# A change to a kernel

A Trainium2 kernel in raw Bass. Each change is traced through the code before it is run; then its result is given, and at the end why.

## The kernel

This version passes the check below. Parts that the changes do not touch are left out, as marked.

~~~python
from contextlib import ExitStack
import concourse.bass as bass
from concourse import mybir
ALU = mybir.AluOpType
ACT = mybir.ActivationFunctionType
AX = mybir.AxisListType
F32 = mybir.dt.float32
F32R = mybir.dt.float32r
P = 128
D = 128
S = 64
NB = P // S
# ... lines 13 to 17 left out
def wait_alone(engine, semaphore, value, passed):
    engine.wait_ge(semaphore, value)
    engine.sem_inc(passed, 1)
class Chain:
    def __init__(self, engine, semaphore, start, passed=None):
        self.engine, self.semaphore, self.start, self.passed, self.n = engine, semaphore, start, passed, 0
    def step(self, instruction, before_stats=False):
        self.n += 1
        instruction.then_inc(self.semaphore, 1)
        if before_stats:
            wait_alone(self.engine, self.semaphore, self.start + self.n, self.passed)
# ... lines 29 to 42 stand in the diff
    return ap.rearrange("(p o) -> p o", o=1)
class Split:
    def __init__(self, space, name, shape):
        self.high, self.low = (space.sb(f"{name}_{part}", shape, F32R) for part in ("high", "low"))
def split_matmul(pe, out, left, right, left_at, right_at):
    parts = ((left.high, right.high), (left.high, right.low), (left.low, right.high))
    for n, (a, b) in enumerate(parts):
        last = pe.matmul(out, left_at(a), right_at(b), start=(n == 0), stop=(n == len(parts) - 1))
    return last
def scatter_rows(pool, xn2, slot_of, sorted_x, scattered, g, first, last):
    for n in range(first, last):
        k, choice = n // 2, n % 2
# ... lines 55 to 61 stand in the diff
    G = NT // GT
# ... lines 63 to 69 stand in the diff
        b_l = m.sb("b_l", [P, D])
        wl_rows = m.sb("wl_rows", [P, 4 * D])
        wl_t = m.sb("wl_t", [P, 4, D])
        gate_w, gate_b = m.sb("gate_w", [P, 8]), m.sb("gate_b", [P, 8])
        q_rows = [m.sb(f"q_rows{i}", [P, GT, D]) for i in range(AHEAD)]
        stats = m.sb("stats", [P, GT, 6])
# ... lines 76 to 98 left out
        E = LG.shape[2]
        above, ties = m.sb("above", [P, GT * E, E]), m.sb("ties", [P, GT * E, E])
        before = m.sb("before", [P, E, E])
# ... lines 102 to 113 left out
        numbers, passed_ends = m.sb("numbers", [P, N_SORTED]), m.sb("passed_ends", [P, N_SORTED, E])
        owner, place = m.sb("owner", [P, N_SORTED]), m.sb("place", [P, N_SORTED])
        ps_w = [m.ps(f"ps_w{i}", [P, 512]) for i in range(BANKS)]
        warm = m.sb("warm", [P, 1])
        offsets_loaded, wl_loaded, gate_loaded = m.sem("offsets_loaded"), m.sem("wl_loaded"), m.sem("gate_loaded")
        w_loaded, shared_loaded, masks_set, zeros_set = m.sem("w_loaded"), m.sem("shared_loaded"), m.sem("masks_set"), m.sem("zeros_set")
        loaded = [m.sem(f"loaded{i}") for i in range(AHEAD)]
        full, wl_copied, order = m.sem("full"), m.sem("wl_copied"), m.sem("order")
        var1_ready, rstd1_ready, shift1_ready, cnorm_ready = (m.sem(n) for n in ("var1_ready", "rstd1_ready", "shift1_ready", "cnorm_ready"))
        var2_ready, rstd2_ready, xnorm_ready = m.sem("var2_ready"), m.sem("rstd2_ready"), m.sem("xnorm_ready")
        ct_ready, s_shifted, s_exp, smax_ready = m.sem("ct_ready"), m.sem("s_shifted"), m.sem("s_exp"), m.sem("smax_ready")
        a_ready, at_ready, c2q_ready, cc_ready, cq_ready = (m.sem(n) for n in ("a_ready", "at_ready", "c2q_ready", "cc_ready", "cq_ready"))
        b_shifted, b_exped, batt_ready, bcol_ready = m.sem("b_shifted"), m.sem("b_exped"), m.sem("batt_ready"), m.sem("bcol_ready")
        x_offset, z_added, xt_ready, logits_ready = m.sem("x_offset"), m.sem("z_added"), m.sem("xt_ready"), m.sem("logits_ready")
        h_ready, x_added = m.sem("h_ready"), m.sem("x_added")
        ws1_high, ws1_low, xn_high, xn_low = m.sem("ws1_high"), m.sem("ws1_low"), m.sem("xn_high"), m.sem("xn_low")
        route_constants, counts_ready, base_ready, slots_ready = (m.sem(n) for n in ("route_constants", "counts_ready", "base_ready", "slots_ready"))
        experts_loaded, cleared = m.sem("experts_loaded"), m.sem("cleared")
        totals_read, tails_ready, tails_filled = m.sem("totals_read"), m.sem("tails_ready"), m.sem("tails_filled")
        diff_ready, ratio_ready = m.sem("diff_ready"), m.sem("ratio_ready")
        scattered, ctx_stored = [m.sem(f"scattered{i}") for i in range(KEPT)], m.sem("ctx_stored")
        w1_all, w2_all = experts
# ... lines 136 to 182 left out
        USES = list(filled())
        NUMBER = {name: n for n, name in enumerate(USES)}
        def bank(*name):
            return ps_w[NUMBER[name] % BANKS]
        def full_at(*name):
            return NUMBER[name] + 1
        def read_by(kind, g, part=0):
            return {"wl": (wl_copied, 1), "ct": (ct_ready, 3 * g + 2), "qt": (ct_ready, 3 * g + 3), "gate": (logits_ready, g + 1),
                    "down": (x_added, 2 * g + part + 1), "s": (smax_ready, g + 1), "mrow": (b_shifted, g + 1), "z": (z_added, g + 1),
# ... lines 192 to 198 stand in the diff
                sp.dma_start(X[:, ds(GT * g, GT), :], x_dram[:, ds(GT * g, GT), :]).then_inc(loaded[g % AHEAD], 16)
                sp.dma_start(q_rows[g % AHEAD][:], q_dram[:, ds(GT * g, GT), :]).then_inc(loaded[g % AHEAD], 16)
            load(0)
            sp.dma_start(w_cq[:], column(T["L0_xattn_w_cq"])).then_inc(w_loaded, 16)
            sp.dma_start(w_q[:], column(T["L0_xattn_w_q"])).then_inc(w_loaded, 16)
# ... lines 204 to 217 left out
            for g in range(G):
                sp.wait_ge(ct_ready, 3 * g + 3)
                sp.dma_start(ctx_cols[g], q_t[:]).then_inc(ctx_stored, 16)
# ... lines 221 to 235 left out
            for t in range(E * REGION, sorted_x.shape[0] // SLOTS):
                sp.dma_start(sorted_x[t * SLOTS:(t + 1) * SLOTS, :].rearrange("(p a) d -> p (a d)", p=P), zeros[:]).then_inc(cleared, 16)
            sp.wait_ge(tails_ready, 1)
            for e in range(E):
                row = sp.value_load(tail_row[0:1, e:e + 1], min_val=e * REGION * SLOTS, max_val=((e + 1) * REGION - 1) * SLOTS)
                sp.dma_start(sorted_x[ds(row, SLOTS), :].rearrange("(p a) d -> p (a d)", p=P), zeros[:]).then_inc(tails_filled, 16)
            sp.wait_ge(tails_filled, 16 * E)
# ... lines 243 to 248 stand in the diff
            pool.wait_ge(masks_set, 1)
            pool.affine_select(out=ident[:], in_=ident[:], compare_op=ALU.not_equal, fill=1.0, base=0,
                               pattern=[[-1, P]], channel_multiplier=1).then_inc(masks_set, 1)
            pool.memset(minus_half[:], -0.5).then_inc(zeros_set, 1)
            pool.memset(a_diag[:], 0.0).then_inc(zeros_set, 1)
            pool.wait_ge(zeros_set, 2)
            def set_route_constants():
# ... lines 256 to 265 left out
                pool.iota(region_start[:], pattern=[[REGION * SLOTS, E]], base=-1, channel_multiplier=0,
                          allow_small_or_imprecise_dtypes=True).then_inc(route_constants, 1)
                pool.iota(limits[:], pattern=[[SLOTS, MAX_TILES]], base=0, channel_multiplier=0,
                          allow_small_or_imprecise_dtypes=True).then_inc(route_constants, 1)
                pool.iota(numbers[:], pattern=[[1, N_SORTED]], base=0, channel_multiplier=0,
                          allow_small_or_imprecise_dtypes=True).then_inc(route_constants, 1)
                pool.iota(region_row[:], pattern=[[REGION * SLOTS, E]], base=0, channel_multiplier=0,
# ... lines 273 to 285 left out
            def offset_x(g):
                pool.wait_ge(cnorm_ready, GT * (g + 1))
                x_g = X[:, GT * g:GT * (g + 1), :]
                pool.tensor_tensor(x_g, x_g, b_l[:].unsqueeze(1).to_broadcast([P, GT, D]), ALU.add).then_inc(x_offset, 1)
            def scatter(g, first, last):
                pool.wait_ge(xnorm_ready, GT * (g + 1))
                pool.wait_ge(slots_ready, g + 1)
                scatter_rows(pool, xn2[g % KEPT], slot_of, sorted_x, scattered[g % KEPT], g, first, last)
# ... lines 294 to 300 left out
            for t in range(TURNS):
# ... lines 302 to 323 left out
                        let_pass("up", c, SC - 1)
                    scatter(c, 3, GT)
                if c == G - 1:
                    scatter(c, GT, 2 * GT)
                if t + 2 < G:
# ... lines 329 to 334 stand in the diff
                if g >= 2:
                    act.wait_ge(full, full_at("c2q", g - 2, 1))
                act.wait_ge(shift1_ready, g + 1)
                for k in range(GT):
                    act.activation(c_rows[g % 2][:, k, :], X[:, GT * g + k, :], ACT.Identity, bias=shift1[g % 2][:, k:k + 1],
# ... lines 340 to 393 left out
            for t in range(TURNS):
# ... lines 395 to 415 left out
                    take_hidden(c, range(SC // 2, SC))
                if t == 0:
                    act.wait_ge(shared_loaded, 64)
                    act.copy(ws1_s.high[:], ws1[:]).then_inc(ws1_high, 1)
                if a is not None and b is not None:
# ... lines 421 to 426 stand in the diff
            def step(ins):
                state["order"] += 1
                ins.then_inc(order, 1)
                dve.wait_ge(order, state["order"])
            def x_row(g, k):
                return X[:, GT * g + k, :]
# ... lines 433 to 449 left out
            def logits(g):
                dve.wait_ge(full, full_at("gate", g))
                dve.tensor_tensor(LG[:, ds(GT * g, GT), :], bank("gate", g)[:, 0:GT * E].rearrange("p (k e) -> p k e", e=E),
                                  gate_b[:].unsqueeze(1).to_broadcast([P, GT, E]), ALU.add).then_inc(logits_ready, 1)
                dve.wait_ge(logits_ready, g + 1)
            def ranks(g):
                if g == 0:
                    dve.wait_ge(route_constants, 14)
                lg, rank = LG[:, ds(GT * g, GT), :], rank_all[:, ds(GT * g, GT), :]
# ... lines 459 to 466 left out
                step(dve.tensor_reduce(rank.rearrange("p t e -> p (t e)"), above[:], AX.X, ALU.add))
                step(dve.tensor_scalar(chosen[:].rearrange("p e t -> p t e"), rank, 2.0, None, ALU.is_lt))
                step(dve.tensor_reduce(counts[g % 2][:], chosen[:], AX.X, ALU.add))
# ... lines 470 to 472 left out
            def slots(g):
# ... lines 474 to 480 left out
                dve.tensor_tensor(picked_lg[:], picked[:, :, ks, :], LG[:, ks, :].unsqueeze(1).to_broadcast([P, 2, GT, E]), ALU.mult)
                step(dve.tensor_tensor(picked_run[:], picked[:, :, ks, :],
                                       running[:].rearrange("p e t -> p t e").unsqueeze(1).to_broadcast([P, 2, GT, E]), ALU.mult))
                dve.tensor_reduce(values[:, :, ks], picked_lg[:], AX.X, ALU.add)
                step(dve.tensor_reduce(slot[:, :, ks], picked_run[:], AX.X, ALU.add))
                dve.tensor_copy(slot_of[:, :, ks], slot[:, :, ks]).then_inc(slots_ready, 1)
            def place_tiles():
# ... lines 488 to 494 left out
                step(dve.tensor_reduce(tiles[:], more[:], AX.X, ALU.add))
                step(dve.tensor_tensor_scan(ends[:], ones[:, 0:E], tiles[:], 0.0, ALU.mult, ALU.add))
                step(dve.tensor_tensor(passed_ends[:], ends[:].unsqueeze(1).to_broadcast([P, N_SORTED, E]),
                                       numbers[:].unsqueeze(2).to_broadcast([P, N_SORTED, E]), ALU.is_le))
                step(dve.tensor_reduce(owner[:], passed_ends[:], AX.X, ALU.add))
                step(dve.tensor_scalar(expert_of[:], owner[:], float(E - 1), None, ALU.min))
                step(dve.tensor_scalar(spare[:], tiles[:], -1.0, float(REGION), ALU.mult, ALU.add))
                step(dve.tensor_tensor(passed_ends[:], passed_ends[:], spare[:].unsqueeze(1).to_broadcast([P, N_SORTED, E]), ALU.mult))
                step(dve.tensor_reduce(place[:], passed_ends[:], AX.X, ALU.add))
                step(dve.tensor_tensor(place[:], place[:], numbers[:], ALU.add))
                step(dve.tensor_copy(tile_of[:], place[:]))
            def place_rows():
                step(dve.tensor_tensor(moved[:], ends[:], tiles[:], ALU.subtract))
                step(dve.tensor_scalar(moved[:], moved[:], float(SLOTS), None, ALU.mult))
# ... lines 509 to 512 left out
                step(dve.tensor_reduce(y_move[:].rearrange("p c t -> p (c t)"), move, AX.X, ALU.add))
                step(dve.tensor_tensor(y_row[:], slot[:], y_move[:], ALU.add))
                step(dve.tensor_copy(y_row_of[:], y_row[:]))
            def compare_choices():
                dve.tensor_tensor(diff[:], values[:, 1, :], values[:, 0, :], ALU.subtract).then_inc(diff_ready, 1)
            def weigh_choices():
                dve.wait_ge(ratio_ready, 1)
                step(dve.tensor_scalar(den[:], ratio[:], 1.0, None, ALU.add))
                step(dve.reciprocal(w_first[:], den[:]))
                step(dve.tensor_tensor(w_second[:], w_first[:], ratio[:], ALU.mult))
# ... lines 523 to 527 left out
            def shift_scores(g):
# ... lines 529 to 533 left out
                step(dve.tensor_reduce(row_max[:], s_view, AX.X, ALU.max))
# ... lines 535 to 537 left out
            def shift_batches(g):
# ... lines 539 to 542 left out
                step(dve.tensor_reduce(bm[:], m_view, AX.X, ALU.max))
                dve.tensor_tensor(b_shift[:].rearrange("p (b c) -> p b c", c=S), m_view,
                                  bm[:].unsqueeze(2).to_broadcast([GT, NB, S]), ALU.subtract).then_inc(b_shifted, 1)
            def attention_weights(g):
                dve.wait_ge(s_exp, g + 1)
                step(dve.tensor_reduce(row_sum[:], weights[:], AX.X, ALU.add))
# ... lines 549 to 555 left out
            def batch_weights(g):
                dve.wait_ge(b_exped, g + 1)
                b_view = b_exp[:].rearrange("p (b c) -> p b c", c=S)
                step(dve.tensor_reduce(bsum[:], b_view, AX.X, ALU.add))
# ... lines 560 to 569 left out
            def add_z(g):
                dve.wait_ge(x_offset, g + 1)
                dve.wait_ge(full, full_at("z", g))
                x_g = X[:, ds(GT * g, GT), :]
# ... lines 574 to 593 left out
            def add_shared(g, half):
                dve.wait_ge(full, full_at("down", g, half))
                x_g = X[:, ds(GT * g + half * GT // 2, GT // 2), :]
# ... lines 597 to 620 left out
            step(dve.tensor_reduce(bias_sum[:], biases[:], AX.X, ALU.add))
            statistics1(1)
            dve.wait_ge(gate_loaded, 32)
            for t in range(TURNS):
# ... lines 625 to 651 left out
                    statistics1(t + 2)
                if b is not None:
                    normalise2(b)
                weighted(a)
                if t == 0:
# ... lines 657 to 662 stand in the diff
            def begin(*name):
                n = NUMBER[name]
                assert n == state["uses"], (name, n, state["uses"])
                state["uses"] += 1
                if n >= BANKS:
                    pe.wait_ge(*read_by(*USES[n - BANKS]))
                return ps_w[n % BANKS]
            def transpose_c_and_q(g):
                w = begin("ct", g)
                for k in range(GT):
                    pe.wait_ge(cnorm_ready, GT * g + k + 1)
                    last = pe.transpose(w[:, k * P:(k + 1) * P], c_rows[g % 2][:, k, :], ident[:])
# ... lines 675 to 677 left out
                for k in range(GT):
                    last = pe.transpose(w[:, k * P:(k + 1) * P], q_rows[g % AHEAD][:, k, :], ident[:])
# ... lines 680 to 695 left out
            def transpose_maxima(g):
                w = begin("mrow", g)
                pe.wait_ge(smax_ready, g + 1)
                pe.transpose(w[0:GT, 0:P], s_max[:], ident[:]).then_inc(full, 1)
            def transpose_weights(g):
                w = begin("at", g)
                pe.wait_ge(a_ready, NB * (g + 1))
                for k in range(GT):
                    last = pe.transpose(w[:, k * P:(k + 1) * P], a_diag[:, k, :], ident[:])
# ... lines 705 to 707 left out
                pe.transpose(w[:, 0:GT], b_att[:], ident[0:GT, 0:GT]).then_inc(full, 1)
# ... lines 709 to 737 left out
            def transpose_xn(g):
                w = begin("xt", g)
                for k in range(GT):
                    pe.wait_ge(xnorm_ready, GT * g + k + 1)
                    last = pe.transpose(w[:, k * P:(k + 1) * P], xn2[g % KEPT][:, k, :], ident[:])
# ... lines 743 to 795 left out
            for t in range(TURNS):
# ... lines 797 to 811 left out
                if t == 0:
                    pe.wait_ge(wl_loaded, 32)
                    w = begin("wl", 0)
                    for j in range(4):
                        last = pe.transpose(w[:, j * P:(j + 1) * P], wl_rows[:, j * D:(j + 1) * D], ident[:])
# ... lines 817 to 826 left out
                transpose_weights(a)
                if c is not None:
                    feed_up(c, range(SC // 2))
                attend(a)
                if c is not None:
# ... lines 832 to 837 stand in the diff
    c = batches_of(raw)
    act.copy(ctx_t.high[:, :, 0:NB, :], c)
    return act.copy(ctx_t.high[:, :, NB, :], c[:, :, 0, :])
def low_context(dve, ctx_t, raw):
# ... lines 842 to 848 stand in the diff
    W1 = w1_all.shape[2]
    DH = T["L1_xattn_wv"].shape[2]
# ... lines 851 to 865 stand in the diff
        xt_psum, xt_ready, w1_ready = m.sem("xt_psum"), m.sem("xt_ready"), m.sem("w1_ready")
        high_made, x_high = m.sem("high_made"), m.sem("x_high")
        h_psum, h_ready, y_psum, y_ready = m.sem("h_psum"), m.sem("h_ready"), m.sem("y_psum"), m.sem("y_ready")
        U = 4
        PEEL = 2 * U + N_SORTED % U
        TURNS = (N_SORTED - PEEL) // U
        warm = m.sb("warm", [P, 1])
        loading = [m.sb(f"loading{i}", [P, w.high.shape[1]]) for i, w in enumerate(layer1)]
        layer1_loaded, layer1_high, layer1_low = m.sem("layer1_loaded"), m.sem("layer1_high"), m.sem("layer1_low")
        ctx_loaded, ctx_high, ctx_low = m.sem("ctx_loaded"), m.sem("ctx_high"), m.sem("ctx_low")
        N_LOADS = 5
        x_dram = sorted_x.rearrange("(n k p) d -> n p k d", k=K, p=P)
        y_dram = sorted_y.rearrange("(n k p) d -> n p k d", k=K, p=P)
        def tiles(engine, body):
            for n in range(PEEL):
                body(0, n)
# ... lines 882 to 888 stand in the diff
                return sp.value_load(tile_of[0:1, ds(n, 1)], min_val=0, max_val=x_dram.shape[0] - 1)
            def load(i, c):
                t = tile_number(U * i + c)
# ... lines 892 to 897 stand in the diff
                    for w, name in zip(loading, ("wq", "wk")):
                        sp.dma_start(w[:], T[f"L1_xattn_{name}"].rearrange("d n h -> d (n h)")).then_inc(layer1_loaded, 16)
                    for parity in range(2):
                        sp.dma_start(loading[2][:].rearrange("d (a j h) -> d a j h", a=2, h=DH)[:, parity],
                                     T["L1_xattn_wv"].rearrange("d (j a) h -> d j a h", a=2)[:, :, parity, :]).then_inc(layer1_loaded, 16)
                    sp.dma_start(loading[3][:], T["L1_ffn_w1"]).then_inc(layer1_loaded, 16)
                    sp.dma_start(ctx_raw[:], ctx_cols[0]).then_inc(ctx_loaded, 16)
# ... lines 905 to 907 left out
        @block.gpsimd
        def _(pool):
            def store(i, c):
                n = U * i + c
                pool.wait_ge(y_ready, n + 1)
                pool.dma_start(y_dram[ds(n, 1)].rearrange("n p k d -> p (n k) d"), y_rows[c % RY][:]).then_inc(stored[c % RY], 16)
            tiles(pool, store)
            for q in range(RY):
                pool.wait_ge(stored[q], 16 * len([n for n in range(N_SORTED) if n % RY == q]))
        @block.vector
        def _(dve):
            def copy_w1(i, c):
                n = U * i + c
                if not (isinstance(n, int) and n < RW):
                    dve.wait_ge(y_ready, n - RW + 1)
                e = dve.value_load(expert_of[0:1, ds(n, 1)], min_val=0, max_val=E - 1)
                weights = w1_all[:, ds(e, 1), 0:HC * P].rearrange("p a b -> p (a b)")
                dve.tensor_copy(w1[c % RW].high[:], weights).then_inc(high_made, 1)
                dve.tensor_copy(biases[c % RW][:], w1_all[:, ds(e, 1), HC * P:].rearrange("p a b -> p (a b)"))
                dve.wait_ge(high_made, n + 1)
                dve.tensor_tensor(w1[c % RW].low[:], weights, w1[c % RW].high[:], ALU.subtract).then_inc(w1_ready, 1)
            def low_x(i, c):
                n = U * i + c
                dve.wait_ge(x_high, n + 1)
                dve.tensor_tensor(x_t[c % 2].low[:], ps_x[c % 2][:, 0:SLOTS], x_t[c % 2].high[:], ALU.subtract).then_inc(xt_ready, 1)
            def take_y(i, c):
                n = U * i + c
                dve.wait_ge(y_psum, n + 1)
                if not (isinstance(n, int) and n < RY):
                    dve.wait_ge(stored[c % RY], 16 * (i + c // RY))
                dve.tensor_tensor(y_rows[c % RY][:], ps_y[c % 2][:, 0:SLOTS].rearrange("p (k d) -> p k d", d=D),
                                  biases[c % RW][:, HC:].unsqueeze(1).to_broadcast([P, K, D]), ALU.add).then_inc(y_ready, 1)
# ... lines 940 to 948 stand in the diff
                    copy_w1(0, n + 3)
                low_x(0, n + 2)
                take_y(0, n)
                if 3 <= n < 3 + len(layer1):
                    low_layer1(n - 3)
                if n == 8:
                    dve.wait_ge(ctx_high, 1)
                    low_context(dve, ctx_t, ctx_raw).then_inc(ctx_low, 1)
            with dve.Fori(0, TURNS) as i:
                for c in range(U):
                    copy_w1(i, PEEL + c)
                    low_x(i, PEEL + c)
# ... lines 961 to 966 stand in the diff
                n = U * i + c
                act.wait_ge(xt_psum, n + 1)
                if not (isinstance(n, int) and n < 2):
                    act.wait_ge(h_psum, HC * (n - 1))
                act.copy(x_t[c % 2].high[:], ps_x[c % 2][:, 0:SLOTS]).then_inc(x_high, 1)
            def gelu(i, c):
                n = U * i + c
                if not (isinstance(n, int) and n < 2):
                    act.wait_ge(y_psum, n - 1)
                for j in range(HC):
# ... lines 977 to 982 stand in the diff
                take_x(0, n + 1)
                gelu(0, n)
                if n == 2:
                    act.wait_ge(layer1_loaded, 16 * N_LOADS)
                if 2 <= n < 2 + len(layer1):
                    act.copy(layer1[n - 2].high[:], loading[n - 2][:]).then_inc(layer1_high, 1)
                if n == 7:
                    act.wait_ge(ctx_loaded, 16)
                    high_context(act, ctx_t, ctx_raw).then_inc(ctx_high, 1)
# ... lines 992 to 996 left out
        @block.tensor
        def _(pe):
            def transposes(i, c):
# ... lines 1000 to 1003 left out
                for k in range(K):
                    last = pe.transpose(ps_x[c % 2][:, k * P:(k + 1) * P], x_rows[c % RX][:, k, :], ident[:])
                last.then_inc(xt_psum, 1)
            def up(i, c):
# ... lines 1008 to 1010 left out
                for j in range(HC):
                    if not (isinstance(n, int) and n == 0):
                        pe.wait_ge(h_ready, HC * (n - 1) + j + 1)
                    split_matmul(pe, ps_h[j][:, 0:SLOTS], w1[c % RW], x_t[c % 2], lambda w: w[:, j * P:(j + 1) * P],
                                 lambda x: x[:]).then_inc(h_psum, 1)
            def down(i, c):
                n = U * i + c
                e = pe.value_load(expert_of[0:1, ds(n, 1)], min_val=0, max_val=E - 1)
                pe.wait_ge(h_ready, HC * (n + 1))
                if not (isinstance(n, int) and n < 2):
                    pe.wait_ge(y_ready, n - 1)
                for k in range(K):
                    for j in range(HC):
# ... lines 1024 to 1029 stand in the diff
            for n in range(PEEL - 2):
                transposes(0, n + 2)
                up(0, n + 1)
                down(0, n)
            with pe.Fori(0, TURNS) as i:
                for c in range(U):
                    transposes(i, PEEL + c)
                    up(i, PEEL + c - 1)
                    down(i, PEEL + c - 2)
# ... lines 1039 to 1045 stand in the diff
    J = N_HEADS // 2
    H = T["L1_ffn_w1"].shape[1]
    HC = H // P
# ... lines 1049 to 1055 stand in the diff
        fb1, fb2 = m.sb("fb1", [P, HC]), m.sb("fb2", [P, D])
        mask = [m.sb(f"mask{i}", [P, GT, S]) for i in range(2)]
        xn_rows, xn4_rows = m.sb("xn_rows", [P, GT, D]), m.sb("xn4_rows", [P, GT, D])
        xn_t = Split(m, "xn_t", [P, GW])
        warm = m.sb("warm", [P, 1])
        stats, mv = m.sb("stats", [P, GT, 6]), m.sb("mv", [P, GT, 2])
# ... lines 1062 to 1074 left out
        ps_s = m.ps("ps_s", [P, 2, J * S])
        ps_w = [m.ps(f"ps_w{i}", [P, 512]) for i in range(BANKS)]
        w_loaded, half_set = m.sem("w_loaded"), m.sem("half_set")
        ctx_loaded, ctx_high, ctx_low = m.sem("ctx_loaded"), m.sem("ctx_high"), m.sem("ctx_low")
        mask_loaded = [m.sem(f"mask_loaded{i}") for i in range(2)]
        full, free = m.sem("full"), [m.sem(f"free{i}") for i in range(BANKS)]
        s_psum, s_taken, s_shifted, s_exp, probs_ready = (m.sem(n) for n in ("s_psum", "s_taken", "s_shifted", "s_exp", "probs_ready"))
        x_var, x_rstd, x_normed = m.sem("x_var"), m.sem("x_rstd"), m.sem("x_normed")
        var4_ready, rstd4_ready, xn4_ready = m.sem("var4_ready"), m.sem("rstd4_ready"), m.sem("xn4_ready")
        high_ready, order, pool_order = m.sem("high_ready"), m.sem("order"), m.sem("pool_order")
        gathered_0, added_0 = [m.sem(f"gathered_0_{k}") for k in range(GT)], m.sem("added_0")
        gathered, added = [m.sem(f"gathered{i}") for i in range(2)], m.sem("added")
        biased, y_ready = m.sem("biased"), m.sem("y_ready")
        stored = [m.sem(f"stored{i}") for i in range(2)]
# ... lines 1089 to 1185 left out
            return ps_w[NUMBER[name] % BANKS]
        def full_at(*name):
            return NUMBER[name] + 1
        def free_of(*name):
            return free[NUMBER[name] % BANKS]
# ... lines 1191 to 1197 stand in the diff
                sp.dma_start(ctx_raw[:], ctx_cols[g]).then_inc(ctx_loaded, 16)
            def load_mask(g):
                sp.dma_start(mask[g % 2][:], mask_dram[:, ds(GT * g, GT), :]).then_inc(mask_loaded[g % 2], 16)
            for k in range(2):
                sp.wait_ge(gathered_0[k], 16 * 2)
# ... lines 1203 to 1212 left out
            for g in range(G):
# ... lines 1214 to 1219 left out
                if g >= 2:
                    sp.wait_ge(y_ready, 2 * (g - 1))
                    sp.dma_start(x_out[:, ds(GT * (g - 2), GT), :], X[:, ds(GT * (g - 2), GT), :]).then_inc(stored[g % 2], 16)
            sp.wait_ge(y_ready, 2 * (G - 1))
            sp.dma_start(x_out[:, ds(GT * (G - 2), GT), :], X[:, ds(GT * (G - 2), GT), :]).then_inc(stored[G % 2], 16)
            for half in range(2):
                sp.wait_ge(y_ready, 2 * (G - 1) + half + 1)
                ks = ds(GT * (G - 1) + half * GT // 2, GT // 2)
                sp.dma_start(x_out[:, ks, :], X[:, ks, :]).then_inc(stored[(G + 1) % 2], 16)
            sp.wait_ge(stored[G % 2], 16 * G // 2)
            sp.wait_ge(stored[(G + 1) % 2], 16 * (G // 2 + 1))
        @block.gpsimd
        def _(pool):
# ... lines 1233 to 1237 left out
            def gather_first(ks):
                for k in ks:
                    for choice in range(2):
                        pool.indirect_dma_start(out=back[:, choice, k, :], out_offset=None, in_=sorted_y,
                                                in_offset=bass.IndirectOffsetOnAxis(ap=y_row_of[:, choice, k:k + 1], axis=0)
                                                ).then_inc(gathered_0[k], 16)
            def gather(g, ks):
# ... lines 1245 to 1248 left out
                for k in ks:
                    for choice in range(2):
                        pool.indirect_dma_start(out=(back_1 if g == 1 else back)[:, choice, k, :], out_offset=None, in_=sorted_y,
                                                in_offset=bass.IndirectOffsetOnAxis(ap=y_row_of[:, choice, GT * g + k:GT * g + k + 1], axis=0)
                                                ).then_inc(gathered[g % 2], 16)
            def add_experts(g):
                pool.wait_ge(gathered[g % 2], 16 * 2 * GT * ((g + 1) // 2))
                x_g = X[:, ds(GT * g, GT), :]
                for choice, w in enumerate((w_first, w_second)):
# ... lines 1258 to 1273 left out
            def add_bias(g):
                pool.wait_ge(xn4_ready, GT * (g + 1))
                x_g = X[:, ds(GT * g, GT), :]
                pool.tensor_tensor(x_g, x_g, fb2[:].unsqueeze(1).to_broadcast([P, GT, D]), ALU.add).then_inc(biased, 1)
            def add_last_bias(half):
# ... lines 1279 to 1284 stand in the diff
            def scores_made(p):
                pool.wait_ge(s_psum, p + 1)
            gather_first((0, 1, 2))
            pool.wait_ge(half_set, 1)
            root_first(0)
# ... lines 1290 to 1337 left out
        @block.tensor
        def _(pe):
# ... lines 1340 to 1349 left out
            def transposes(w, source):
                for k in range(GT):
                    last = pe.transpose(w[:, k * P:(k + 1) * P], source[:, k, :], ident[:])
                last.then_inc(full, 1)
            def first_transposes(name, half):
# ... lines 1355 to 1357 left out
                for n, k in enumerate(ks):
                    last = pe.transpose(w[:, n * P:(n + 1) * P], xn_rows[:, k, :], ident[:])
# ... lines 1360 to 1366 left out
            def last_transposes(name, half):
                pe.wait_ge(xn4_ready, GT * (G - 1) + (half + 1) * GT // 2)
                w = begin(name, G - 1)
                for n in range(GT // 2):
                    last = pe.transpose(w[:, n * P:(n + 1) * P], xn4_rows[:, half * GT // 2 + n, :], ident[:])
# ... lines 1372 to 1408 left out
            def project_k(g, js):
                for j in js:
# ... lines 1411 to 1413 left out
                    split_matmul(pe, w[:], wk, ctx_t, lambda a: a[:, j * P:(j + 1) * P], lambda x: x[:, :, 0:NB, :]).then_inc(full, 1)
            def project_v(p, hs):
                for h in hs:
# ... lines 1417 to 1419 left out
                    split_matmul(pe, w[:], ctx_t, wv, lambda x: x[:, p % GT, h:h + NB, :].rearrange("p b t -> p (b t)"),
# ... lines 1421 to 1440 left out
            def transpose_probs(p):
                for half in range(2):
                    pe.wait_ge(probs_ready, 2 * p + half + 1)
                    w = begin("pt", p, half)
                    for jj in range(J // 2):
                        last = pe.transpose(w[:, jj * P:(jj + 1) * P],
                                            probs[p % 2][:, half * (J // 2) + jj, :, :].rearrange("p a t -> p (a t)"), ident[:])
# ... lines 1448 to 1582 left out
        @block.scalar
        def _(act):
            def high_ctx(g):
                act.wait_ge(full, full_at("v", GT * g - 1, 1))
                act.wait_ge(ctx_loaded, 16 * g)
                high_context(act, ctx_t, ctx_raw).then_inc(ctx_high, 1)
# ... lines 1589 to 1657 left out
                act.activation(shifted[:], shifted[:], ACT.Exp).then_inc(s_exp, 1)
            def take_hidden(g, js):
                for j in js:
                    if g > 0 and j == 0:
                        act.wait_ge(full, full_at("down", g - 1, 1))
                    if g == 0 and j == 0:
# ... lines 1664 to 1669 stand in the diff
                take_v(p, range(2))
            high_first("xna", 0)
            take_v(GT - 1, range(2))
            high_ctx(1)
            take_first("qa", 0)
# ... lines 1675 to 1763 left out
        @block.vector
        def _(dve):
# ... lines 1766 to 1770 left out
            def row_of(p):
                return X[:, ds(p, 1), :].rearrange("p a b -> p (a b)")
# ... lines 1773 to 1779 left out
            def low_ctx(g):
                dve.wait_ge(ctx_high, g)
                low_context(dve, ctx_t, ctx_raw).then_inc(ctx_low, 1)
            def add_first(k):
                dve.wait_ge(gathered_0[k], 16 * 2)
                for choice, w in enumerate((w_first, w_second)):
# ... lines 1786 to 1841 left out
            def subtract_maxima(p):
                flat = shifted[:].rearrange("p h (j t) -> p (h j) t", t=S)
                dve.wait_ge(s_taken, p + 1)
                step(dve.tensor_reduce(r_max[:], flat, AX.X, ALU.max))
# ... lines 1846 to 1849 left out
            def normalise_probs(p):
                dve.wait_ge(s_exp, p + 1)
                e3 = shifted[:].rearrange("p h (j t) -> p (h j) t", t=S)
                step(dve.tensor_reduce(r_sum[:], e3, AX.X, ALU.add))
# ... lines 1854 to 1863 left out
            def finish(g, half):
                dve.wait_ge(full, full_at("down", g, half))
                dve.wait_ge(biased, G + half if g == G - 1 else g + 1)
                x_g = X[:, ds(GT * g + half * GT // 2, GT // 2), :]
                ins = dve.tensor_tensor(x_g, x_g, bank("down", g, half)[:, 0:GT // 2 * D].rearrange("p (k d) -> p k d", d=D), ALU.add)
                ins.then_inc(y_ready, 1)
                dve.wait_ge(y_ready, 2 * g + half + 1)
                dve.sem_inc(free_of("down", g, half), 1)
# ... lines 1872 to 1879 left out
            dve.sem_inc(added_0, 1)
# ... lines 1881 to 1930 left out
def build(nc, T, out):
    NT = T["x"].shape[0] * T["x"].shape[1] // P
    E = T["L0_ffn_gate_w"].shape[1]
    HC = T["L0_ffn_w1"].shape[2] // P
    SLOTS = 2 * P
    N_SORTED = (2 * NT * P + E * (SLOTS - 1)) // SLOTS
    REGION = NT * P // SLOTS + 1
    SORTED_ROWS = (E * REGION + N_SORTED - 2 * NT * P // SLOTS) * SLOTS
# ... lines 1939 to 1946 stand in the diff
        layer1 = [Split(m, name, [P, width]) for name, width in (("wq", J * P), ("wk", J * P), ("wv", J * P), ("f1", FH))]
# ... lines 1948 to 1959 stand in the diff
                cum = [m3.sb(f"cum{i}", [P, E]) for i in range(2)]
# ... lines 1961 to 1969 stand in the diff
    from concourse import mybir as _mybir
    from concourse.bass_utils import run_bass_kernel_spmd as _run
    nc = _bacc.Bacc("TRN2", target_bir_lowering=False, num_devices=1)
    arrays, tensors = {}, {}
    for name in inputs:
# ... lines 1975 to 1981 left out
~~~

## The check

Each version is built for the chip and then run in the instruction-level simulator with its race detector on. The run must end, and the outputs must be finite and agree with the reference within bounds. A version can fail by a data race, a semaphore race, a deadlock, NaN or inf, wrong values, a read of memory that it has not written, or a refusal by the build. The simulator fills memory that was never written with NaN and refuses most reads of bytes that still belong to an earlier tile.

## Change 1, to the kernel above

~~~diff
--- before.py
+++ after.py
@@ -29,14 +29,14 @@
         else:
             self.engine.wait_ge(self.semaphore, self.start + self.n)
 class Space:
-    def __init__(self, nc, ctx, tag):
-        self.nc, self.ctx, self.tag = nc, ctx, tag
+    def __init__(self, nc, ctx, tag, sems):
+        self.nc, self.ctx, self.tag, self.sems = nc, ctx, tag, sems
     def sb(self, name, shape, dtype=F32):
         return self.ctx.enter_context(self.nc.sbuf_tensor(f"{self.tag}_{name}", shape, dtype))
     def ps(self, name, shape):
         return self.ctx.enter_context(self.nc.psum_tensor(f"{self.tag}_{name}", shape, F32))
     def sem(self, name):
-        return self.ctx.enter_context(self.nc.semaphore(f"{self.tag}_{name}"))
+        return self.sems.enter_context(self.nc.semaphore(f"{self.tag}_{name}"))
 def rows(ap):
     return ap.rearrange("b s d -> (b s) d").rearrange("(t p) d -> p t d", p=P)
 def column(ap):
@@ -55,7 +55,7 @@
         t = GT * g + k
         pool.indirect_dma_start(out=sorted_x, out_offset=bass.IndirectOffsetOnAxis(ap=slot_of[:, choice, t:t + 1], axis=0),
                                 in_=xn2[:, k, :], in_offset=None).then_inc(scattered, 16)
-def phase_a(nc, T, X, LG, routing, routed, experts, sorted_x, ctx_cols, ident):
+def phase_a(nc, block, sems, T, X, LG, routing, routed, experts, sorted_x, ctx_cols, ident, first_done):
     rank_all, slot_of, cum, ones, zeros, SLOTS, REGION, N_SORTED = routing
     w_first, w_second, y_row_of, expert_of, tile_of = routed
     NT = X.shape[1]
@@ -63,7 +63,7 @@
     MAX_TILES = NT * P // SLOTS
     BANKS, AHEAD, KEPT = 8, 3, 4
     with ExitStack() as ctx:
-        m = Space(nc, ctx, "a")
+        m = Space(nc, ctx, "a", sems)
         w_cq, w_q, w_c = m.sb("w_cq", [P, 1]), m.sb("w_q", [P, 1]), m.sb("w_c", [P, 1])
         biases = m.sb("biases", [P, 3])
         bias_sum = m.sb("bias_sum", [P, 1])
@@ -192,7 +192,6 @@
                     "sums": (base_ready, g + 1), "at": (at_ready, g + 1), "bcol": (bcol_ready, g + 1),
                     "up": (h_ready, SC * g + part + 1), "c2q": (cq_ready, NB * g + part + 1),
                     "xt": (xn_low, g + 1), "totals": (totals_read, 1)}[kind]
-        block = ctx.enter_context(nc.Block())
         @block.sync
         def _(sp):
             def load(g):
@@ -243,6 +242,7 @@
             sp.wait_ge(experts_loaded, 16 * EXPERT_LOADS)
             sp.wait_ge(cleared, 16 * (sorted_x.shape[0] // SLOTS - E * REGION))
             sp.wait_ge(ctx_stored, 16 * G)
+            sp.sem_inc(first_done, 1)
         @block.gpsimd
         def _(pool):
             pool.memset(ident[:], 0.0).then_inc(masks_set, 1)
@@ -329,6 +329,7 @@
                     root1(t + 2)
             for i in range(KEPT):
                 pool.wait_ge(scattered[i], 16 * 2 * NT // KEPT)
+            pool.sem_inc(first_done, 1)
         @block.scalar
         def _(act):
             def normalise1(g):
@@ -421,6 +422,8 @@
                     take_xn(b)
             act.wait_ge(diff_ready, 1)
             act.activation(ratio[:], diff[:], ACT.Exp).then_inc(ratio_ready, 1)
+            act.wait_ge(ratio_ready, 1)
+            act.sem_inc(first_done, 1)
         @block.vector
         def _(dve):
             state = {"order": 0}
@@ -657,6 +660,7 @@
                     dve.wait_ge(ws1_high, 1)
                     dve.tensor_tensor(ws1_s.low[:], ws1[:], ws1_s.high[:], ALU.subtract).then_inc(ws1_low, 1)
             weigh_choices()
+            dve.sem_inc(first_done, 1)
         @block.tensor
         def _(pe):
             state = {"uses": 0}
@@ -832,6 +836,8 @@
                     feed_up(c, range(SC // 2, SC))
                 if b is not None:
                     transpose_xn(b)
+            pe.wait_ge(full, len(USES))
+            pe.sem_inc(first_done, 1)
 def batches_of(raw):
     return raw[:].rearrange("p (k b t) -> p k b t", b=NB, t=S)
 def high_context(act, ctx_t, raw):
@@ -842,7 +848,7 @@
     c = batches_of(raw)
     dve.tensor_tensor(ctx_t.low[:, :, 0:NB, :], c, ctx_t.high[:, :, 0:NB, :], ALU.subtract)
     return dve.tensor_tensor(ctx_t.low[:, :, NB, :], c[:, :, 0, :], ctx_t.high[:, :, NB, :], ALU.subtract)
-def phase_d(nc, T, layer1, experts, expert_of, tile_of, sorted_x, sorted_y, ctx_cols, ctx_raw, ctx_t, ident, SLOTS, N_SORTED):
+def phase_d(nc, block, sems, T, layer1, experts, expert_of, tile_of, sorted_x, sorted_y, ctx_cols, ctx_raw, ctx_t, ident, SLOTS, N_SORTED, first_done, experts_done):
     w1_all, w2_all = experts
     E = w1_all.shape[1]
     HC = w2_all.shape[1] // E
@@ -851,15 +857,15 @@
     K = SLOTS // P
     RX, RY, RW = 4, 4, 4
     with ExitStack() as ctx:
-        m = Space(nc, ctx, "d")
+        m = Space(nc, ctx, "d", sems)
         x_rows = [m.sb(f"x_rows{i}", [P, K, D]) for i in range(RX)]
         y_rows = [m.sb(f"y_rows{i}", [P, K, D]) for i in range(RY)]
         x_t = [Split(m, f"x_t{i}", [P, SLOTS]) for i in range(2)]
         w1 = [Split(m, f"w1_{i}", [P, HC * P]) for i in range(RW)]
         biases = [m.sb(f"biases_{i}", [P, W1 - HC * P]) for i in range(RW)]
         h_t = [m.sb(f"h_t{i}", [P, HC, SLOTS]) for i in range(2)]
+        ps_y = [m.ps(f"ps_y{i}", [P, 512]) for i in range(2)]
         ps_h = [m.ps(f"ps_h{j}", [P, 512]) for j in range(HC)]
-        ps_y = [m.ps(f"ps_y{i}", [P, 512]) for i in range(2)]
         ps_x = [m.ps(f"ps_x{i}", [P, 512]) for i in range(2)]
         loaded = [m.sem(f"loaded{i}") for i in range(RX)]
         stored = [m.sem(f"stored{i}") for i in range(RY)]
@@ -882,7 +888,6 @@
             with engine.Fori(0, TURNS) as i:
                 for c in range(U):
                     body(i, PEEL + c)
-        block = ctx.enter_context(nc.Block())
         @block.sync
         def _(sp):
             def tile_number(n):
@@ -892,6 +897,7 @@
                 if not (isinstance(i, int) and i == 0 and c < RX):
                     sp.wait_ge(xt_psum, U * i + c - RX + 1)
                 sp.dma_start(x_rows[c % RX][:], x_dram[ds(t, 1)].rearrange("n p k d -> p (n k) d")).then_inc(loaded[c % RX], 16)
+            sp.wait_ge(first_done, 5)
             for n in range(PEEL):
                 load(0, n)
                 if n == 2:
@@ -940,9 +946,11 @@
             def low_layer1(n):
                 dve.wait_ge(layer1_high, n + 1)
                 dve.tensor_tensor(layer1[n].low[:], loading[n][:], layer1[n].high[:], ALU.subtract).then_inc(layer1_low, 1)
-            for n in range(3):
-                copy_w1(0, n)
+            dve.wait_ge(first_done, 5)
+            copy_w1(0, 0)
+            copy_w1(0, 1)
             low_x(0, 0)
+            copy_w1(0, 2)
             low_x(0, 1)
             for n in range(PEEL - 2):
                 if n + 3 < PEEL:
@@ -961,6 +969,8 @@
                     take_y(i, PEEL + c - 2)
             take_y(TURNS - 1, PEEL + U - 2)
             take_y(TURNS - 1, PEEL + U - 1)
+            dve.wait_ge(y_ready, N_SORTED)
+            dve.sem_inc(experts_done, 1)
         @block.scalar
         def _(act):
             def take_x(i, c):
@@ -977,6 +987,7 @@
                     act.wait_ge(h_psum, HC * n + j + 1)
                     act.activation(h_t[c % 2][:, j, :], ps_h[j][:, 0:SLOTS], ACT.Gelu,
                                    bias=biases[c % RW][:, j:j + 1]).then_inc(h_ready, 1)
+            act.wait_ge(first_done, 5)
             act.activation(warm[:], ident[:, 0:1], ACT.Gelu)
             take_x(0, 0)
             for n in range(PEEL - 1):
@@ -1024,6 +1035,7 @@
                         last = pe.matmul(ps_y[c % 2][:, k * D:(k + 1) * D], h_t[c % 2][:, j, k * P:(k + 1) * P],
                                          w2_all[:, ds(e * HC + j, 1), :].rearrange("p a b -> p (a b)"), start=(j == 0), stop=(j == HC - 1))
                 last.then_inc(y_psum, 1)
+            pe.wait_ge(first_done, 5)
             transposes(0, 0)
             up(0, 0)
             transposes(0, 1)
@@ -1039,7 +1051,7 @@
             up(TURNS - 1, PEEL + U - 1)
             down(TURNS - 1, PEEL + U - 2)
             down(TURNS - 1, PEEL + U - 1)
-def phase_c(nc, T, X, layer1, w_first, w_second, y_row_of, sorted_y, ctx_cols, ctx_raw, ctx_t, ident, out):
+def phase_c(nc, block, sems, T, X, layer1, w_first, w_second, y_row_of, sorted_y, ctx_cols, ctx_raw, ctx_t, ident, out, experts_done):
     NT = X.shape[1]
     G = NT // GT
     N_HEADS, DH = T["L1_xattn_wq"].shape[1], T["L1_xattn_wq"].shape[2]
@@ -1049,7 +1061,7 @@
     Q_SCALE = DH ** -0.5
     BANKS, V_RING = 6, 5
     with ExitStack() as ctx:
-        m = Space(nc, ctx, "c")
+        m = Space(nc, ctx, "c", sems)
         wq, wk, wv, f1 = layer1
         wo = m.sb("wo", [P, J, D])
         f2 = m.sb("f2", [P, HC, D])
@@ -1191,7 +1203,6 @@
         def free_at(*name):
             return NUMBER[name] // BANKS + 1
         HIGHS = {name: n for n, name in enumerate(n for n in NUMBER if n[0] in ("xna", "xnb", "xn", "x4", "x4a", "x4b"))}
-        block = ctx.enter_context(nc.Block())
         @block.sync
         def _(sp):
             def load_ctx(g):
@@ -1279,6 +1290,7 @@
                 pool.wait_ge(xn4_ready, GT * (G - 1) + (half + 1) * GT // 2)
                 x_h = X[:, ds(GT * (G - 1) + half * GT // 2, GT // 2), :]
                 pool.tensor_tensor(x_h, x_h, fb2[:].unsqueeze(1).to_broadcast([P, GT // 2, D]), ALU.add).then_inc(biased, 1)
+            pool.wait_ge(experts_done, 1)
             pool.memset(minus_half[:], -0.5).then_inc(half_set, 1)
             def values_made(p):
                 pool.wait_ge(full, full_at("pv", p, NB - 1))
@@ -1664,6 +1676,7 @@
                         act.wait_ge(added, 1)
                     act.wait_ge(full, full_at("up", g, j))
                     act.activation(h_t[:, j, :], bank("up", g, j)[:], ACT.Relu, bias=fb1[:, j:j + 1]).then_inc(free_of("up", g, j), 1)
+            act.wait_ge(experts_done, 1)
             act.activation(warm[:], ident[:, 0:1], ACT.Exp)
             take_k(0, range(J))
             for p in range(GT - 1):
@@ -1939,8 +1952,9 @@
     sorted_x = nc.dram_tensor("sorted_x", [SORTED_ROWS, D], F32, kind="Internal").ap()
     ctx_cols = nc.dram_tensor("ctx_cols", [NT // GT, P, GW], F32, kind="Internal").ap()
     sorted_y = nc.dram_tensor("sorted_y", [N_SORTED * SLOTS, D], F32, kind="Internal").ap()
-    with ExitStack() as ctx:
-        m = Space(nc, ctx, "k")
+    with ExitStack() as ctx, ExitStack() as sems, nc.Block() as block:
+        m = Space(nc, ctx, "k", sems)
+        first_done, experts_done = m.sem("first_done"), m.sem("experts_done")
         X, ident = m.sb("X", [P, NT, D]), m.sb("ident", [P, P])
         w_first, w_second = m.sb("w_first", [P, NT]), m.sb("w_second", [P, NT])
         J, FH = T["L1_xattn_wq"].shape[1] // 2, T["L1_ffn_w1"].shape[1]
@@ -1948,12 +1962,12 @@
         y_row_of = m.sb("y_row_of", [P, 2, NT], mybir.dt.uint32)
         ctx_raw, ctx_t = m.sb("ctx_raw", [P, GW]), Split(m, "ctx_t", [P, GT, NB + 1, S])
         with ExitStack() as moe:
-            m2 = Space(nc, moe, "e")
+            m2 = Space(nc, moe, "e", sems)
             expert_of = m2.sb("expert_of", [P, N_SORTED], mybir.dt.int32)
             tile_of = m2.sb("tile_of", [P, N_SORTED], mybir.dt.int32)
             experts = (m2.sb("w1_all", [P, E, HC * P + HC + D]), m2.sb("w2_all", [P, E * HC, D]))
             with ExitStack() as rest:
-                m3 = Space(nc, rest, "f")
+                m3 = Space(nc, rest, "f", sems)
                 LG = m3.sb("LG", [P, NT, E])
                 slot_of = m3.sb("slot_of", [P, 2, NT], mybir.dt.uint32)
                 rank_all = m3.sb("rank_all", [P, NT, E])
@@ -1961,9 +1975,9 @@
                 ones, zeros = m3.sb("ones", [P, P]), m3.sb("zeros", [P, SLOTS * D // P])
                 routing = (rank_all, slot_of, cum, ones, zeros, SLOTS, REGION, N_SORTED)
                 routed = (w_first, w_second, y_row_of, expert_of, tile_of)
-                phase_a(nc, T, X, LG, routing, routed, experts, sorted_x, ctx_cols, ident)
-            phase_d(nc, T, layer1, experts, expert_of, tile_of, sorted_x, sorted_y, ctx_cols, ctx_raw, ctx_t, ident, SLOTS, N_SORTED)
-        phase_c(nc, T, X, layer1, w_first, w_second, y_row_of, sorted_y, ctx_cols, ctx_raw, ctx_t, ident, out)
+                phase_a(nc, block, sems, T, X, LG, routing, routed, experts, sorted_x, ctx_cols, ident, first_done)
+            phase_d(nc, block, sems, T, layer1, experts, expert_of, tile_of, sorted_x, sorted_y, ctx_cols, ctx_raw, ctx_t, ident, SLOTS, N_SORTED, first_done, experts_done)
+        phase_c(nc, block, sems, T, X, layer1, w_first, w_second, y_row_of, sorted_y, ctx_cols, ctx_raw, ctx_t, ident, out, experts_done)
 def kernel(**inputs):
     import numpy as _np
     import concourse.bacc as _bacc
~~~

### Trace

1. The hunks in order.
- `Space` takes `sems`, and `sem()` enters that stack, while SBUF and PSUM tensors stay on the phase's own `ctx`.
- `phase_a`, `phase_d` and `phase_c` receive a shared `block`, and each phase's own `nc.Block()` is removed.
- Phase a: SP, Pool, ACT, DVE and PE each end with `sem_inc(first_done, 1)`. ACT first waits `ratio_ready` 1, and PE first waits `full` at `len(USES)`.
- Phase d: `ps_y` is allocated before `ps_h`. SP, DVE, ACT and PE begin with `wait_ge(first_done, 5)`. `copy_w1(0, 2)` moves behind `low_x(0, 0)`. DVE ends with a wait on `y_ready` at `N_SORTED` and an increment of `experts_done`.
- Phase c: Pool and ACT wait `experts_done` 1.
- `build` opens one Block and creates the two semaphores.

2. Names and semaphore count. No semaphore is released between phases now. Phase a prints about 60, phase d 23, phase c about 40, plus two. That is about 125 against the 256 per NeuronCore that the Trainium skill's overview gives. The tags "a", "d", "c" and "k" keep the names apart, for example `a_full` and `c_full`. The Block is the last item of the `with`, so it exits before the semaphore stack. The printed lines do not show how Block treats a second `@block.sync`; nothing printed contradicts appending.

3. What did the first removed block end guarantee, and does `first_done` replace it? Five engines add one each, so 5 is reached only when all have added.
- SP adds after `tails_filled`, `experts_loaded`, `cleared` and `ctx_stored`, so the DRAM writes of zeros and context and the expert loads have landed.
- Pool adds after each `scattered[i]` reaches `16 * 2 * NT // KEPT`, so the scatters into `sorted_x` have landed.
- ACT adds after its last activation completes.
- DVE's last operations are `step` calls, each waited on through `order`.
- PE waits for every bank use; `begin` numbers the uses in order and each adds one to `full`.

The plain increments are sequencer operations that do not show completion by themselves, but each follows a completion wait. This closes phase a's memory, eight PSUM banks included.

4. Phase d's Pool has no `first_done` wait. Its first instruction is `pool.wait_ge(y_ready, n + 1)` with n = 0. `y_ready` becomes 1 in `take_y(0, 0)` on DVE, behind DVE's `wait_ge(first_done, 5)`. The store is ordered transitively.

5. Does the DVE reorder deadlock? The order is now w1(0), w1(1), low_x(0), w1(2), low_x(1). `low_x(0, 0)` needs `x_high` 1. ACT makes it in `take_x(0, 0)` after `xt_psum` 1, which `transposes(0, 0)` makes without any w1. `up(0, 0)` uses slot 0, copied first. In the loop n = 0 copies w1(3), then low_x(2) and take_y(0); each slot is still filled in increasing n, and `w1_ready` rises 1, 2, 3 as before. `take_x(0, 2)` needs `h_psum` at HC, made by up(0), whose weights and low x are ready. No cycle appears.

6. Phase c's PE has no new wait. Which banks does it meet? `BANKS` is 6. `ps_s` is [P, 2, J*S]; with J = 8 (half of the probabilities then fills 4*128 = 512 columns) it takes 2*512*4 = 4096 bytes, two banks. J itself is an input shape that is not printed. With HC = 4, phase d has `ps_y` in banks 0 and 1, `ps_h` in 2 to 5 and `ps_x` in 6 and 7; phase c has `ps_s` in 0 and 1 and `ps_w` in 2 to 7.

Early `project_k` writes therefore meet `ps_h` and `ps_x`. The last `down` waits `h_ready` at HC*N_SORTED, after ACT's last read of `ps_h`. The `ps_x` readers are ACT's high copy and DVE's low subtraction. PE's `up` starts with three lines that are left out, but its operands need both results. Only `ps_y` can still be under a DVE read. Its banks become `ps_s`, whose scores need projected queries. Those come through the gathers, and `pool.wait_ge(experts_done, 1)` precedes the gathers. The swap is what makes this hold.

7. Does PE read finished `wk`, `wv` and `ctx_t`? ACT writes the last high parts around n = 5 and n = 7, and DVE writes the low parts around n = 6 and n = 8, all before the final tiles. PE has waited for later ACT increments (`h_ready`) and consumes later DVE ones. ACT and DVE queues are strict FIFO by the Trainium skill's TensorE page, and the waited increments are attached to instructions behind those writes.

8. SBUF reuse by phase c. The `moe` space and phase d's buffers are freed for phase c.
- `w1_all`, `biases` and `w1` are last read by DVE or ACT, or by matmuls before `y_psum` N_SORTED; `experts_done` covers them.
- `w2_all`, `x_t`, `h_t` and `x_rows` are read by PE before its last `y_psum`, which DVE needs for its last `y_ready`.
- SP starts phase c with `sp.wait_ge(gathered_0[k], 16 * 2)`, behind Pool's waits, so its loads come late enough.

9. What of `y_rows`? The last four buffers are read by store DMAs that begin only after `y_ready`. Pool waits for `stored[q]`, so everything behind its gathers is safe. DVE's `add_first` waits for `gathered_0`. ACT, however, waits only `experts_done`, which says nothing about the stores, and then runs `take_k(0, range(J))` and `take_v`. Do those outputs lie on `y_rows`?

With E = 8 and HC = 4, `w1_all` is 8*644*4 = 20608 bytes and `w2_all` 16384. With 4 KiB of `x_rows`, `y_rows` sits about 41 to 45 KiB past the base, again on unprinted shapes. Phase c's printed tensors end near 17 KiB: `wo` 4096, `f2` 2048, masks 2048, row buffers 4096, `xn_t` 4096. `warm` is at about 16 KiB, clear of `y_rows`. The K and V buffers are in lines 1062 to 1074, which are left out. A collision would be a data race, but no printed line establishes one.

10. DRAM. `sorted_y` is read by `gather_first` on Pool after every `stored[q]` wait, so the completion semaphores order write and read. `ctx_raw` is reloaded by SP after the gathers, while phase d's `ctx_high` and `ctx_low` readers ran at n = 7 and 8.

11. Weighing. Semaphores, banks, DRAM and most SBUF reuse close. The riskiest new PSUM access is PE's early `project_k` into `ps_w`; `pe.wait_ge(h_ready, HC * (n + 1))` in the last `down` closes it for `ps_h`. The open risk is ACT's early K and V writes against the last `y_rows` stores, which depends on an unseen layout. The forecast is a pass, with a data race as the main alternative.

Verdict before the run: it passes the check (chance of passing: 60 in 100).

### Result

The version passed the check.

## Why change 1 passed

A near version failed with a data race:

~~~text
RaceCondition: Single-core race (core 0)
READ(e_tile_of) without proper synchronization with prior op WRITE(e_tile_of) which is DVE instruction #989, but this READ is only synchronized with DVE instructions through #978.
Prior Instruction I-3542 : DVE TensorCopy wait:S[a_order]>=348 out=[dt.int32@e_tile_of_set:[[71, 128], [1, 71]]] in=[dt.float32@a_place_set:[[71, 128], [1, 71]]]  update:S[a_order]++1
Current Instruction I-6174 :  SP TensorLoad out=[R[SP_tmp_load_e_tile_of_6173]] in=[dt.int32@e_tile_of_set:[[71, 1], [1, 1]]] 
~~~

From that version to this one (the hunks that bear on the fault; 10 others are left out):

~~~diff
--- before.py
+++ after.py
@@ -243,4 +243,5 @@
             sp.wait_ge(cleared, 16 * (sorted_x.shape[0] // SLOTS - E * REGION))
             sp.wait_ge(ctx_stored, 16 * G)
+            sp.sem_inc(first_done, 1)
         @block.gpsimd
         def _(pool):
@@ -329,4 +330,5 @@
             for i in range(KEPT):
                 pool.wait_ge(scattered[i], 16 * 2 * NT // KEPT)
+            pool.sem_inc(first_done, 1)
         @block.scalar
         def _(act):
@@ -421,4 +423,6 @@
             act.wait_ge(diff_ready, 1)
             act.activation(ratio[:], diff[:], ACT.Exp).then_inc(ratio_ready, 1)
+            act.wait_ge(ratio_ready, 1)
+            act.sem_inc(first_done, 1)
         @block.vector
         def _(dve):
@@ -657,4 +661,5 @@
                     dve.tensor_tensor(ws1_s.low[:], ws1[:], ws1_s.high[:], ALU.subtract).then_inc(ws1_low, 1)
             weigh_choices()
+            dve.sem_inc(first_done, 1)
         @block.tensor
         def _(pe):
@@ -832,4 +837,6 @@
                 if b is not None:
                     transpose_xn(b)
+            pe.wait_ge(full, len(USES))
+            pe.sem_inc(first_done, 1)
 def batches_of(raw):
     return raw[:].rearrange("p (k b t) -> p k b t", b=NB, t=S)
@@ -891,4 +898,5 @@
                     sp.wait_ge(xt_psum, U * i + c - RX + 1)
                 sp.dma_start(x_rows[c % RX][:], x_dram[ds(t, 1)].rearrange("n p k d -> p (n k) d")).then_inc(loaded[c % RX], 16)
+            sp.wait_ge(first_done, 5)
             for n in range(PEEL):
                 load(0, n)
@@ -939,7 +947,9 @@
                 dve.wait_ge(layer1_high, n + 1)
                 dve.tensor_tensor(layer1[n].low[:], loading[n][:], layer1[n].high[:], ALU.subtract).then_inc(layer1_low, 1)
-            for n in range(3):
-                copy_w1(0, n)
+            dve.wait_ge(first_done, 5)
+            copy_w1(0, 0)
+            copy_w1(0, 1)
             low_x(0, 0)
+            copy_w1(0, 2)
             low_x(0, 1)
             for n in range(PEEL - 2):
@@ -976,4 +988,5 @@
                     act.activation(h_t[c % 2][:, j, :], ps_h[j][:, 0:SLOTS], ACT.Gelu,
                                    bias=biases[c % RW][:, j:j + 1]).then_inc(h_ready, 1)
+            act.wait_ge(first_done, 5)
             act.activation(warm[:], ident[:, 0:1], ACT.Gelu)
             take_x(0, 0)
@@ -1023,4 +1036,5 @@
                                          w2_all[:, ds(e * HC + j, 1), :].rearrange("p a b -> p (a b)"), start=(j == 0), stop=(j == HC - 1))
                 last.then_inc(y_psum, 1)
+            pe.wait_ge(first_done, 5)
             transposes(0, 0)
             up(0, 0)
@@ -1938,5 +1954,6 @@
     sorted_y = nc.dram_tensor("sorted_y", [N_SORTED * SLOTS, D], F32, kind="Internal").ap()
     with ExitStack() as ctx, ExitStack() as sems, nc.Block() as block:
-        m = Space(nc, ctx, "k")
+        m = Space(nc, ctx, "k", sems)
+        first_done, experts_done = m.sem("first_done"), m.sem("experts_done")
         X, ident = m.sb("X", [P, NT, D]), m.sb("ident", [P, P])
         w_first, w_second = m.sb("w_first", [P, NT]), m.sb("w_second", [P, NT])
~~~

The break could come most easily where phase d's SP reads `tile_of`, which phase a's DVE writes in `place_tiles`. With one shared `block` there is no block end between them. SP's first use is `sp.value_load(tile_of[0:1, ds(n, 1)], ...)`.

In this version `sp.wait_ge(first_done, 5)` stands before it. The five engines each add one to `first_done`. DVE adds only after `weigh_choices()`, and `step(dve.tensor_copy(tile_of[:], place[:]))` has by then been waited for through `order`. So the value 5 implies that the copy completed.

The near version had neither the increments nor the waits. Its message names exactly this pair: I-3542, the DVE TensorCopy into `e_tile_of`, and I-6174, the SP TensorLoad. SP was synchronized with DVE only through #978, while the copy is #989.

The deciding rule comes from the message and the skill's overview: engines have independent instruction streams, and only a semaphore orders them.

`experts_done` was also absent there, since the printed hunks add its creation. Whether `ps_y` already stood before `ps_h` there is not printed. The near run stopped earlier, so what those lines prevent alone is not run.

On a chip. No chip run of this version is shown, and a pass in the simulator leaves that open.

The trace in hindsight. The forecast was right. Step 3 decided it: five additions, each behind a completion wait, cover phase a's writes, `tile_of` among them, though it never names that buffer. 

Step 2 rested on a guess about a repeated `@block.sync`; the pass settles that the build accepts it. Step 6 assumed J = 8 and HC = 4, and steps 6 and 9 rested on left-out lines. The doubt in step 9, ACT's early K and V writes against the last `y_rows` stores, is settled only in that the race detector reported nothing in this run; the layout stays unprinted.

To carry over. When separate blocks are merged into one, find each engine's first access to what the earlier phase wrote, register loads such as `value_load` included, and its first write to what the earlier phase read (in PSUM, its first access to a bank that the earlier phase used), and check that a wait or an explicit drain that covers those earlier writes and reads precedes it, directly or through another engine.
